# Rescheduling the last batch's residual reload in a hand-synchronised LayerNorm, windowed-attention and gated-FFN kernel

A Trainium2 kernel in raw Bass, reviewed for correctness before it was run.

## The reference

~~~python
import numpy as np
import jax
import jax.numpy as jnp
def _softmax(x, axis=-1):
    return jax.nn.softmax(x, axis=axis)
def _gelu(x):
    return jax.nn.gelu(x, approximate=True)
def _silu(x):
    return jax.nn.silu(x)
def _sigmoid(x):
    return jax.nn.sigmoid(x)
def _layernorm(x, axis=-1, eps=1e-05):
    m = jnp.mean(x, axis=axis, keepdims=True)
    v = jnp.var(x, axis=axis, keepdims=True)
    return (x - m) / jnp.sqrt(v + eps)
def _scatter_add(tgt, idx, src, axis=0):
    return tgt.at[idx].add(src)
def _segment_sum(src, seg, n):
    return jax.ops.segment_sum(src, seg, n)
kernel_name = 'mk_recurrent_d1_jaxref_r2_9a3359'
def setup_inputs(seed: int=0):
    np.random.seed(seed)
    _w = jnp.asarray
    def _L0_attn_setup():
        import jax, jax.numpy as jnp
        import numpy as np
        D_MODEL = 512
        N_HEADS = 16
        D_K = D_MODEL // N_HEADS
        WINDOW = 256
        NEG_INF = -1e+30
        key = jax.random.key(seed)
        ks = jax.random.split(key, 9)
        d = D_MODEL
        scale = 0.02
        return {'x': jax.random.normal(ks[0], (1, 1024, d), dtype=jnp.float32), 'Wq': jax.random.normal(ks[1], (d, d), dtype=jnp.float32) * scale, 'bq': jax.random.normal(ks[2], (d,), dtype=jnp.float32) * scale, 'Wk': jax.random.normal(ks[3], (d, d), dtype=jnp.float32) * scale, 'bk': jax.random.normal(ks[4], (d,), dtype=jnp.float32) * scale, 'Wv': jax.random.normal(ks[5], (d, d), dtype=jnp.float32) * scale, 'bv': jax.random.normal(ks[6], (d,), dtype=jnp.float32) * scale, 'Wo': jax.random.normal(ks[7], (d, d), dtype=jnp.float32) * scale, 'bo': jax.random.normal(ks[8], (d,), dtype=jnp.float32) * scale}
    _L0_attn_in = _L0_attn_setup()
    def _L0_ffn_setup():
        import jax, jax.numpy as jnp
        import numpy as np
        MAX_VAL = 100.0
        key = jax.random.key(seed)
        k1, k2, k3 = jax.random.split(key, 3)
        B, S, D_IN, D_OUT = (4, 4096, 512, 512)
        x = jax.random.normal(k1, (B, S, D_IN), dtype=jnp.float32)
        weights = jax.random.normal(k2, (D_OUT, D_IN), dtype=jnp.float32)
        scale = jnp.ones((D_OUT,), dtype=jnp.float32)
        bias = jax.random.normal(k3, (D_OUT,), dtype=jnp.float32)
        return {'x': x, 'weights': weights, 'scale': scale, 'bias': bias}
    _L0_ffn_in = _L0_ffn_setup()
    _d = {'L0_attn_x': _L0_attn_in['x'], 'L0_attn_Wq': _L0_attn_in['Wq'], 'L0_attn_bq': _L0_attn_in['bq'], 'L0_attn_Wk': _L0_attn_in['Wk'], 'L0_attn_bk': _L0_attn_in['bk'], 'L0_attn_Wv': _L0_attn_in['Wv'], 'L0_attn_bv': _L0_attn_in['bv'], 'L0_attn_Wo': _L0_attn_in['Wo'], 'L0_attn_bo': _L0_attn_in['bo'], 'L0_ffn_weights': _L0_ffn_in['weights'], 'L0_ffn_scale': _L0_ffn_in['scale'], 'L0_ffn_bias': _L0_ffn_in['bias']}
    _x0 = _d['L0_attn_x']
    _d['L0_attn_x'] = jax.random.normal(jax.random.fold_in(jax.random.key(seed), 1), (8, 1024, 512), dtype=_x0.dtype)
    del _x0
    return _d
def reference(L0_attn_x, L0_attn_Wq, L0_attn_bq, L0_attn_Wk, L0_attn_bk, L0_attn_Wv, L0_attn_bv, L0_attn_Wo, L0_attn_bo, L0_ffn_weights, L0_ffn_scale, L0_ffn_bias):
    def _L0_attn_ref(x, Wq, bq, Wk, bk, Wv, bv, Wo, bo):
        import jax, jax.numpy as jnp
        import numpy as np
        D_MODEL = 512
        N_HEADS = 16
        D_K = D_MODEL // N_HEADS
        WINDOW = 256
        NEG_INF = -1e+30
        B, L, D = x.shape
        H, dk, W = (N_HEADS, D_K, WINDOW)
        def proj(Wm, bm):
            y = jnp.einsum('bld,ed->ble', x, Wm) + bm
            return y.reshape(B, L, H, dk).transpose(0, 2, 1, 3)
        q = proj(Wq, bq)
        k = proj(Wk, bk)
        v = proj(Wv, bv)
        scores = jnp.einsum('bhid,bhjd->bhij', q, k) / jnp.sqrt(jnp.asarray(dk, x.dtype))
        if W < L:
            im = jnp.arange(L) % W
            tile_mask = im[:, None] >= im[None, :]
            scores = jnp.where(tile_mask, scores, NEG_INF)
        probs = jax.nn.softmax(scores, axis=-1)
        attn = jnp.einsum('bhij,bhjd->bhid', probs, v)
        out = attn.transpose(0, 2, 1, 3).reshape(B, L, D)
        out = jnp.einsum('bld,ed->ble', out, Wo) + bo
        return out
    def _L0_ffn_ref(x, weights, scale, bias):
        import jax, jax.numpy as jnp
        import numpy as np
        MAX_VAL = 100.0
        w = (weights >= 0.0).astype(x.dtype) * 2.0 - 1.0
        y = jnp.einsum('bsi,oi->bso', x, w)
        y = y * scale + bias
        y = jnp.clip(y, -MAX_VAL, MAX_VAL)
        return y
    x = L0_attn_x
    xn = _layernorm(x, axis=-1)
    s = _L0_attn_ref(xn, L0_attn_Wq, L0_attn_bq, L0_attn_Wk, L0_attn_bk, L0_attn_Wv, L0_attn_bv, L0_attn_Wo, L0_attn_bo)
    g = _silu(_L0_ffn_ref(xn, L0_ffn_weights, L0_ffn_scale, L0_ffn_bias))
    x = x + s * g
    return x
_drawn_inputs = setup_inputs
def setup_inputs(seed=0):
    import zlib
    import numpy as np
    out = dict(_drawn_inputs(seed))
    spreads = {'L0_ffn_scale': (1.0, 0.2)}
    factors = {'L0_attn_bq': 22.212, 'L0_attn_bk': 64.0, 'L0_ffn_bias': 3.253}
    for name, (base, spread) in spreads.items():
        noise = np.random.default_rng([zlib.crc32(name.encode()), seed]).standard_normal(out[name].shape)
        drawn = base * np.exp(spread * noise) if base else spread * noise
        out[name] = jnp.asarray(drawn.astype(out[name].dtype))
    for name, factor in factors.items():
        out[name] = (out[name] * factor).astype(out[name].dtype)
    return out
~~~

## The kernel before

This version deadlocked:

~~~text
DeadlockException: Deadlock detected!
simulate(): machine quiescent with 7 timeline(s) still parked — deadlock:
  core 0 I-13433: parked on SemWait { wait: SyncWait { sync_type: semaphore, id: 150, ant_name: Some("s_oh"), wait_mode: sem_ge_imm, wait_value: Some(64), wait_reg: None }, receive_overhead_ns: 12 }
  core 0 I-25534: parked on SemWait { wait: SyncWait { sync_type: semaphore, id: 157, ant_name: Some("s_f"), wait_mode: sem_ge_imm, wait_value: Some(59), wait_reg: None }, receive_overhead_ns: 11 }
  core 0 I-26743: parked on SemWait { wait: SyncWait { sync_type: semaphore, id: 109, ant_name: Some("s_r0"), wait_mode: sem_ge_imm, wait_value: Some(480), wait_reg: None }, receive_overhead_ns: 35 }
  core 0 I-26745: parked on DeviceAcquire { device: Engine { engine: Pool, component: WAIT_STAGE }, role: OTHER, parts: DeviceParts { mask: 65535, mode: 0 } }
  core 0 I-26747: parked on DeviceAcquire { device: Engine { engine: Pool, component: WAIT_STAGE }, role: OTHER, parts: DeviceParts { mask: 65535, mode: 0 } }
  core 0 I-28475: parked on SemWait { wait: SyncWait { sync_type: semaphore, id: 111, ant_name: Some("s_o0"), wait_mode: sem_ge_imm, wait_value: Some(464), wait_reg: None }, receive_overhead_ns: 0 }
  core 0 I-28510: parked on SemWait { wait: SyncWait { sync_type: semaphore, id: 97, ant_name: Some("barrier_Pool_Activation_PE_DVE_SP_release"), wait_mode: sem_ge_imm, wait_value: Some(1), wait_reg: None }, receive_overhead_ns: 4 }
  Core 0: SP waits for an instruction of its own.
[cut]
~~~

~~~python
from contextlib import ExitStack
import numpy as np
import concourse.bass as bass
from concourse import mybir
P = 128
B, L, D = 8, 1024, 512
H, DK = 16, 32
NG = 4
NT = 8
NQS = 2
GN = B * NG
NU = GN * NQS
NTILE = B * NT
SW = 32.0
SQ = SW / (DK ** 0.5)
SS = 1.0 / (SW * SW)
EPS = 1e-5
MAXV = 100.0
BIGM = 32768.0
NPT = 8
NSLOT = 6
ALU = mybir.AluOpType
ACT = mybir.ActivationFunctionType
F32 = mybir.dt.float32
F16 = mybir.dt.float16
BF16 = mybir.dt.bfloat16
I32 = mybir.dt.int32
T_TILES = []
T_FIRST = {}
for _n in range(NU):
    for _kb in range(4 * (_n % NQS) + 4):
        _w = 512 - max(0, P * (_kb - 4 * (_n % NQS)))
        _heads = max(h for h in (1, 2, 4) if h * _w <= 512)
        T_FIRST[_n, _kb] = len(T_TILES)
        T_TILES += [(_n, _kb, _w, range(j, j + _heads)) for j in range(0, 4, _heads)]
S_SLOT, S_BEFORE = [], []
_used, _at = {}, 0
for _i in range(NU * 16):
    _wide = 4 * ((_i // 16) % NQS) + (_i % 16) // 4 + 1 > 4
    _at = (_at + _at % 2) % 4 if _wide else _at
    _banks = (_at, _at + 1) if _wide else (_at,)
    S_SLOT.append(_at)
    S_BEFORE.append(max((_used[k] for k in _banks if k in _used), default=-1))
    _used.update({k: _i for k in _banks})
    _at = (_at + len(_banks)) % 4
def units(n):
    return 12 * (n // 2) + 4 * (n % 2)
def wish(kind, a, b):
    if kind == "x":
        return (-3.0 if b < 4 else -2.6) + 0.01 * b if a == 0 else 4 * a - 1.9 + 0.1 * b
    if kind == "qk":
        return (-2.8, -2.7, -2.2, -2.1)[b] if a == 0 else a - 0.92 + 0.2 * b
    if kind == "v":
        return -1.9 + 0.1 * b if a == 0 else 4 * a - 1.1 + 0.2 * b
    if kind == "f":
        return 4 * a + 4.5 + (0.32 if a < B - 2 else 0.25) * b if a < B - 1 else 4 * a + 2.5 + 0.21 * b
    if kind == "o":
        return wish("f", a, b) + 0.2 if a < B - 1 else (4 * a + 4.0 if b < 4 else 4 * a + 4.8) + 0.1 * b
    if kind == "sh":
        return a // 2 + (0.31 if a % 2 == 0 else 0.945)
    return a // 2 + (0.54 if a % 2 == 0 else 1.05)
FILL = {"x": 0.009, "qk": 0.047, "v": 0.047, "f": 0.032, "o": 0.047, "sh": 0.004, "sw": 0.009}
TAKE = {"x": 0.032, "qk": 0.032, "v": 0.02, "f": 0.02, "o": 0.02, "sh": 0.008, "sw": 0.016}
URGENT = ("sh", "sw")
PJ = {}
_todo = sorted((wish(k, a, b), (k, a, b)) for k, na, nb in (
    ("x", B, NT), ("qk", GN, 4), ("v", B, NT), ("f", B, NT), ("o", B, NT), ("sh", NU, 1), ("sw", NU, 1))
    for a in range(na) for b in range(nb))
_free = -9.0
while _todo:
    _now = max(_free, _todo[0][0])
    _pick = next((x for x in _todo[:24] if x[0] <= _now + 0.01 and x[1][0] in URGENT), _todo[0])
    _todo.remove(_pick)
    PJ[_pick[1]] = max(_now, _pick[0])
    _free = PJ[_pick[1]] + FILL[_pick[1][0]] + TAKE[_pick[1][0]]
def at_xt(b, t):
    return PJ["x", b, t]
def at_qk(gn, o):
    return PJ["qk", gn, o]
def at_v(b, t):
    return PJ["v", b, t]
def at_f(b, t):
    return PJ["f", b, t]
def at_o(b, t):
    return PJ["o", b, t]
def at_sh(m):
    return PJ["sh", m, 0]
def at_sw(n):
    return PJ["sw", n, 0]
def at_s(i):
    m, k = divmod(i, 16)
    return m // 2 + (0.3 * k / 16 if m % 2 == 0 else 0.3 + 0.65 * k / 16)
def at_t(n, kb):
    first = max(n // 2 + (0.5 if n % 2 == 0 else 1.08), at_sh(n) + 0.06)
    return first + (0.2 * kb / 4 if n % 2 == 0 else 0.38 * kb / 8)
def at_norm(n):
    return at_t(n, 4 if n % 2 == 0 else 8) + 0.07
def at_r(i):
    return max(PJ["o", i // NT, i % NT] + 0.07, PJ["f", i // NT, i % NT] + 0.25)
def in_time(*strands):
    heads = [[next(s, None), s] for s in strands]
    while True:
        now = min((h[0] for h in heads if h[0] is not None), default=None)
        if now is None:
            return
        for h in heads:
            if h[0] == now:
                h[0] = next(h[1], None)
                break
def in_turn(*strands):
    heads = [[next(s, None), s] for s in strands]
    while True:
        head = min((h for h in heads if h[0] is not None), key=lambda h: h[0][0], default=None)
        if head is None:
            return
        yield head[0][0]
        head[0] = next(head[1], None)
        while head[0] is not None and not head[0][1]:
            yield head[0][0]
            head[0] = next(head[1], None)
class Line:
    def __init__(self, eng):
        self.eng, self.met = eng, {}
    def wait_ge(self, sem, value):
        if value > self.met.get(id(sem), 0):
            self.met[id(sem)] = value
            self.eng.wait_ge(sem, value)
def build(nc, x, wqT, wkT, wvT, woT, wfT, bqk_in, bv, bo, fsc, fbi, idf, idh, mq, mk, zrow, out):
    ctx = ExitStack()
    with ctx:
        def sb(name, shape, dt):
            return ctx.enter_context(nc.sbuf_tensor(name, shape, dt))
        def pb(name, shape, dt):
            return ctx.enter_context(nc.psum_tensor(name, shape, dt))
        def sm(name):
            return ctx.enter_context(nc.semaphore(name))
        Wh = {k: sb(f"wh_{k}", [P, 4, D], F16) for k in "qkvo"}
        Wl = {k: sb(f"wl_{k}", [P, 4, D], F16) for k in "qkvo"}
        Wf = sb("wf", [P, 4, D], F16)
        xTh = [sb(f"xTh{i}", [P, 4, L], F16) for i in range(2)]
        xTl = [sb(f"xTl{i}", [P, 4, L], F16) for i in range(2)]
        Q4 = [sb(f"Q4_{i}", [P, 4, L], F16) for i in range(2)]
        K4 = [sb(f"K4_{i}", [P, 4, L], F16) for i in range(2)]
        sgh = [sb(f"sgh{i}", [P, L], F16) for i in range(2)]
        sgl = [sb(f"sgl{i}", [P, L], F16) for i in range(2)]
        V = sb("V", [P, NSLOT, NT, P], F32)
        PT = sb("PT", [P, NPT, 512], F32)
        Onh = sb("Onh", [P, NSLOT, L], F16)
        Onl = sb("Onl", [P, NSLOT, L], F16)
        xs = sb("xs", [P, NT, D], F32)
        xr = [sb(f"xr{i}", [P, D], F32) for i in range(2)]
        Y = sb("Y", [P, D], F32)
        E = sb("E", [P, D], F32)
        Z = sb("Z", [P, D], F32)
        U = sb("U", [P, D], F32)
        T1 = sb("T1", [P, D], F32)
        Sw = sb("Sw", [P, 4, P], F32)
        Rsb = sb("Rsb", [P, 512], F32)
        Tn = sb("Tn", [P, 512], F32)
        bvb = sb("bvb", [P, D], F32)
        bob = sb("bob", [P, D], F32)
        fsb = sb("fsb", [P, D], F32)
        fbb = sb("fbb", [P, D], F32)
        identf = sb("identf", [P, P], F32)
        identh = sb("identh", [P, P], F16)
        bqk0 = sb("bqk0", [P, 2, NG], F32)
        bqk = sb("bqk", [P, 2, NG], F32)
        st6 = sb("st6", [P, NT, 6], F32)
        mv = sb("mv", [P, NT, 2], F32)
        rs = sb("rs", [P, 3, NT], F32)
        junk = sb("junk", [P, 2, L], BF16)
        a16 = sb("a16", [P, 2, 16], F16)
        sums = sb("sums", [P, 2, 16], F32)
        rsum = sb("rsum", [P, 2, 16], F32)
        cT = sb("cT", [16, 2, P], F16)
        pS = [pb(f"pS{i}", [P, 1024], F32) for i in range(2)]
        pT = [pb(f"pT{i}", [P, 512], F32) for i in range(2)]
        pO = pb("pO", [P, 512], F32)
        pJ = pb("pJ", [P, 512], F32)
        pJc = pJ[0:16, 0:64].bitcast(F16)
        s_id, s_const = sm("s_id"), sm("s_const")
        s_w = {k: sm(f"s_w{k}") for k in "qkvfo"}
        s_x = [sm(f"s_x{i}") for i in range(2)]
        s_r = [sm(f"s_r{i}") for i in range(2)]
        s_o = [sm(f"s_o{i}") for i in range(2)]
        s_q0 = [sm(f"s_q0{i}") for i in range(2)]
        s_qd = [sm(f"s_qd{i}") for i in range(2)]
        s_cd = [sm(f"s_cd{i}") for i in range(2)]
        s_wh, s_wl, s_sg, s_b = sm("s_wh"), sm("s_wl"), sm("s_sg"), sm("s_b")
        s_xt, s_qk, s_vp, s_fp, s_op = sm("s_xt"), sm("s_qk"), sm("s_vp"), sm("s_fp"), sm("s_op")
        s_sh, s_swt = sm("s_sh"), sm("s_swt")
        s_xh, s_xl, s_qh, s_ql, s_v = sm("s_xh"), sm("s_xl"), sm("s_qh"), sm("s_ql"), sm("s_v")
        s_ct, s_R, s_y1, s_t1 = sm("s_ct"), sm("s_R"), sm("s_y1"), sm("s_t1")
        s_lv, s_ln = sm("s_lv"), sm("s_ln")
        s_S, s_a, s_se, s_T, s_p, s_pv = sm("s_S"), sm("s_a"), sm("s_se"), sm("s_T"), sm("s_p"), sm("s_pv")
        s_rs, s_sw, s_dv, s_oh, s_ol = sm("s_rs"), sm("s_sw"), sm("s_dv"), sm("s_oh"), sm("s_ol")
        s_y2, s_g, s_e, s_u, s_t2, s_f = sm("s_y2"), sm("s_g"), sm("s_e"), sm("s_u"), sm("s_t2"), sm("s_f")
        x_view = x.rearrange("b (w t r) d -> b t w r d", w=4, t=NT)
        x_rows = x.rearrange("b (w t r) d -> b w r t d", w=4, t=NT)
        o_view = out.rearrange("b (w t r) d -> b t w r d", w=4, t=NT)
        WKEYS = "qkvfo"
        wsrc = {"q": wqT, "k": wkT, "v": wvT, "f": wfT, "o": woT}
        w_split = {"q": 4, "k": 8, "v": 12, "o": 16}
        def w_stage(key):
            i = WKEYS.index(key)
            return PT[:, 4 * (i % 2):4 * (i % 2) + 4, :]
        def x_loaded(b, t):
            return (s_x[1], 64) if b == 0 and t >= 4 else (s_x[0], 64 * (b + 1))
        def ln_steps(b, late):
            return 0 if (b, late) == (0, False) else 23 if b == 0 else 46 + 31 * (b - 1)
        def placed(gn, which, half):
            if gn == 0 and half == 0:
                return s_q0[which], (13, 12)[which] * 16
            return s_qd[which], (13, 12)[which] * 16 * (gn + 1)
        def v_parts(b):
            g = 0
            while g < NG:
                s = (NG * b + g) % NSLOT
                n = min(NG - g, NSLOT - s)
                yield g, s, n
                g += n
        block = ctx.enter_context(nc.Block())
        @block.tensor
        def _(e):
            ln = Line(e)
            bank = [None, 0]
            def bank_free():
                if bank[0] is not None:
                    ln.wait_ge(bank[0], bank[1])
            def product(when, terms, sem):
                for n, (a, b_) in enumerate(terms):
                    if n > 0 and n % 4 == 0:
                        yield when + 0.0035 * n, False
                    ins = e.matmul(pJ[:, :], a, b_, start=n == 0, stop=n == len(terms) - 1)
                ins.then_inc(sem, 1)
            def transpose_x():
                for b in range(B):
                    for t in range(NT):
                        yield at_xt(b, t), True
                        ln.wait_ge(s_id, 16)
                        ln.wait_ge(s_ln, b * NT + t + 1)
                        bank_free()
                        for c in range(4):
                            ins = e.transpose(pJ[:, c * P:(c + 1) * P], xs[:, t, c * P:(c + 1) * P], identf[:, :])
                        ins.then_inc(s_xt, 1)
                        bank[:] = s_xl, b * NT + t + 1
            def project_qk():
                for gn in range(GN):
                    for o in range(4):
                        yield at_qk(gn, o), True
                        b, g = divmod(gn, NG)
                        which, half = o % 2, o // 2
                        key, d = "qk"[which], b % 2
                        cs = slice(half * 512, half * 512 + 512)
                        ln.wait_ge(s_wh, w_split[key])
                        ln.wait_ge(s_wl, w_split[key])
                        ln.wait_ge(s_xh, b * NT + 4 * half + 4)
                        ln.wait_ge(s_xl, b * NT + 4 * half + 4)
                        bank_free()
                        terms = []
                        for c in range(4):
                            wh, wl = Wh[key][:, c, g * P:(g + 1) * P], Wl[key][:, c, g * P:(g + 1) * P]
                            terms += [(wh, xTh[d][:, c, cs]), (wl, xTh[d][:, c, cs]), (wh, xTl[d][:, c, cs])]
                        bank[:] = s_ql, 4 * gn + o + 1
                        yield from product(at_qk(gn, o), terms, s_qk)
            def project_v():
                for b in range(B):
                    for t in range(NT):
                        yield at_v(b, t), True
                        d, ts = b % 2, slice(t * P, (t + 1) * P)
                        ln.wait_ge(s_wh, w_split["v"])
                        ln.wait_ge(s_wl, w_split["v"])
                        ln.wait_ge(s_xl, b * NT + t + 1)
                        bank_free()
                        terms = []
                        for c in range(4):
                            terms += [(xTh[d][:, c, ts], Wh["v"][:, c, :]), (xTh[d][:, c, ts], Wl["v"][:, c, :]),
                                      (xTl[d][:, c, ts], Wh["v"][:, c, :])]
                        bank[:] = s_v, b * NT + t + 1
                        yield from product(at_v(b, t), terms, s_vp)
            def project_f():
                for b in range(B):
                    for t in range(NT):
                        yield at_f(b, t), True
                        d, ts = b % 2, slice(t * P, (t + 1) * P)
                        ln.wait_ge(s_sg, 2)
                        ln.wait_ge(s_xl, b * NT + t + 1)
                        bank_free()
                        terms = []
                        for c in range(4):
                            terms += [(xTh[d][:, c, ts], Wf[:, c, :]), (xTl[d][:, c, ts], Wf[:, c, :])]
                        bank[:] = s_y1, b * NT + t + 1
                        yield from product(at_f(b, t), terms, s_fp)
            def project_o():
                for b in range(B):
                    for t in range(NT):
                        yield at_o(b, t), True
                        ts = slice(t * P, (t + 1) * P)
                        unit = 8 * b + 6 + t // 4
                        ln.wait_ge(s_wh, w_split["o"])
                        ln.wait_ge(s_wl, w_split["o"])
                        ln.wait_ge(s_oh, unit + 1)
                        ln.wait_ge(s_ol, unit + 1)
                        bank_free()
                        terms = []
                        for g in range(NG):
                            n = (NG * b + g) % NSLOT
                            terms += [(Onh[:, n, ts], Wh["o"][:, g, :]), (Onh[:, n, ts], Wl["o"][:, g, :]),
                                      (Onl[:, n, ts], Wh["o"][:, g, :])]
                        bank[:] = s_t1, b * NT + t + 1
                        yield from product(at_o(b, t), terms, s_op)
            def transpose_shifts():
                for m in range(NU):
                    yield at_sh(m), True
                    ln.wait_ge(s_const, 16 * 22)
                    ln.wait_ge(s_a, 16 * m + 16)
                    bank_free()
                    e.transpose(pJc, a16[:, m % 2, :], identh[:, :]).then_inc(s_sh, 1)
                    bank[:] = s_ct, m + 1
            def transpose_sums():
                for n in range(NU):
                    yield at_sw(n), True
                    ln.wait_ge(s_id, 16)
                    ln.wait_ge(s_sw, n + 1)
                    bank_free()
                    for qi in range(4):
                        ins = e.transpose(pJ[:, qi * P:(qi + 1) * P], Sw[:, qi, :], identf[:, :])
                    ins.then_inc(s_swt, 1)
                    bank[:] = s_R, n + 1
            def scores():
                for i in range(NU * 16):
                    yield at_s(i)
                    m, k = divmod(i, 16)
                    gn, qs = divmod(m, NQS)
                    qi, j = divmod(k, 4)
                    u, qb = gn % 2, 4 * qs + qi
                    base = 512 * (S_SLOT[i] % 2)
                    slot = pS[S_SLOT[i] // 2]
                    qc = slice(qb * P, qb * P + P)
                    for which in range(2):
                        for half in range(qs + 1):
                            ln.wait_ge(*placed(gn, which, half))
                    ln.wait_ge(s_se, S_BEFORE[i] + 1)
                    for k0 in range(0, qb * P, 512):
                        k1 = min(k0 + 512, qb * P)
                        e.matmul(slot[:, base + k0:base + k1], Q4[u][0:96, j, qc], K4[u][0:96, j, k0:k1],
                                 start=True, stop=True)
                    e.matmul(slot[:, base + qb * P:base + qb * P + P], Q4[u][:, j, qc], K4[u][:, j, qc],
                             start=True, stop=True).then_inc(s_S, 1)
            def scores_t():
                for i, (n, kb, width, heads) in enumerate(T_TILES):
                    yield at_t(n, kb) + 0.004 * (heads[0] // len(heads))
                    gn, qs = divmod(n, NQS)
                    u, slot = gn % 2, pT[i % 2]
                    kc = slice(kb * P, kb * P + P)
                    end = 512 * qs + 512
                    ln.wait_ge(s_cd[n % 2], 64 * (n // 2 + 1))
                    ln.wait_ge(s_p, i - 1)
                    for k, j in enumerate(heads):
                        at, q0 = k * width, end - width
                        ins = None
                        if kb >= 4 * qs:
                            ins = e.matmul(slot[:, at:at + P], K4[u][:, j, kc], Q4[u][:, j, q0:q0 + P],
                                           start=True, stop=True)
                            at, q0 = at + P, q0 + P
                        if q0 < end:
                            ins = e.matmul(slot[:, at:at + end - q0], K4[u][0:97, j, kc], Q4[u][0:97, j, q0:end],
                                           start=True, stop=True)
                    ins.then_inc(s_T, 1)
            def outputs():
                for n in range(NU):
                    gn, qs = divmod(n, NQS)
                    s, b, nkb = gn % NSLOT, gn // NG, 4 * qs + 4
                    for kb in range(nkb):
                        yield at_t(n, kb + 1) + 0.02
                        first = T_FIRST[n, kb]
                        width, heads = T_TILES[first][2], len(T_TILES[first][3])
                        ln.wait_ge(s_v, b * NT + kb + 1)
                        if kb == 0:
                            ln.wait_ge(s_dv, n)
                        ln.wait_ge(s_p, first + 4 // heads)
                        for j in range(4):
                            i, k = first + j // heads, j % heads
                            ins = e.matmul(pO[32 * j:32 * j + 32, 512 - width:512], V[:, s, kb, 32 * j:32 * j + 32],
                                           PT[:, i % NPT, k * width:k * width + width], start=kb == 0,
                                           stop=kb == nkb - 1)
                        ins.then_inc(s_pv, 1)
            in_time(in_turn(transpose_x(), project_qk(), project_v(), project_f(), project_o(), transpose_shifts(),
                            transpose_sums()), scores(), scores_t(), outputs())
        @block.scalar
        def _(e):
            ln = Line(e)
            def split_weights():
                for key in "qkvo":
                    yield {"q": -4.0, "k": -3.99, "v": -2.42, "o": -2.25}[key]
                    ln.wait_ge(s_w[key], 16)
                    for h in range(4):
                        e.activation(Wh[key][:, h, :], w_stage(key)[:, h, :], ACT.Copy,
                                     scale=SQ if key == "q" else SW).then_inc(s_wh, 1)
            def stage_qk():
                for gn in range(GN):
                    for o in range(4):
                        yield at_qk(gn, o) + 0.05
                        which, half = o % 2, o // 2
                        cs = slice(half * 512, half * 512 + 512)
                        ln.wait_ge(s_b, 2)
                        if gn > 0:
                            ln.wait_ge(*placed(gn - 1, which, half))
                        ln.wait_ge(s_qk, 4 * gn + o + 1)
                        e.activation(sgh[which][:, cs], pJ[:, :], ACT.Identity,
                                     bias=bqk[:, which, gn % NG:gn % NG + 1]).then_inc(s_qh, 1)
            def row_sums():
                for i in range(NU * 16):
                    yield at_s(i) + 0.045
                    m, k = divmod(i, 16)
                    qi, j = divmod(k, 4)
                    par, col, width = m % 2, 4 * j + qi, (4 * (m % NQS) + qi + 1) * P
                    base = 512 * (S_SLOT[i] % 2)
                    slot = pS[S_SLOT[i] // 2][:, base:base + width]
                    ln.wait_ge(s_rs, m - 1)
                    ln.wait_ge(s_a, i + 1)
                    e.activation(slot, slot, ACT.Exp, bias=a16[:, par, col:col + 1], scale=SS,
                                 accum_out=sums[:, par, col:col + 1]).then_inc(s_se, 1)
            def probabilities():
                for i, (n, kb, width, heads) in enumerate(T_TILES):
                    yield at_t(n, kb) + 0.004 * (heads[0] // len(heads)) + 0.006
                    cols = width * len(heads)
                    if i >= NPT:
                        n0, kb0, _, heads0 = T_TILES[i - NPT]
                        ln.wait_ge(s_pv, units(n0) + kb0 + 1)
                    ln.wait_ge(s_T, i + 1)
                    e.activation(PT[:, i % NPT, 0:cols], pT[i % 2][:, 0:cols], ACT.Exp, scale=SS).then_inc(s_p, 1)
            def gates():
                for i in range(NTILE):
                    yield at_f(*divmod(i, NT)) + 0.075
                    ln.wait_ge(s_g, 7 * i + 1)
                    e.activation(E[:, :], E[:, :], ACT.Exp, scale=-1.0).then_inc(s_e, 1)
            in_time(split_weights(), stage_qk(), row_sums(), probabilities(), gates())
        @block.vector
        def _(e):
            ln = Line(e)
            def constants():
                yield -3.9
                ln.wait_ge(s_const, 16 * 22)
                e.tensor_scalar(bqk[:, 0, :], bqk0[:, 0, :], SQ, None, ALU.mult).then_inc(s_b, 1)
                e.tensor_scalar(bqk[:, 1, :], bqk0[:, 1, :], SW, None, ALU.mult).then_inc(s_b, 1)
            def split_weights():
                for key in WKEYS:
                    yield (-3.05, -3.04, -2.4, -2.3, -2.2)[WKEYS.index(key)]
                    src = w_stage(key)
                    ln.wait_ge(s_w[key], 16)
                    if key == "f":
                        e.tensor_scalar(src, src, 0.0, 2.0, ALU.is_ge, ALU.mult).then_inc(s_sg, 1)
                        ln.wait_ge(s_sg, 1)
                        e.tensor_scalar(Wf[:, :, :], src, -1.0, None, ALU.add).then_inc(s_sg, 1)
                        continue
                    for h in range(4):
                        ln.wait_ge(s_wh, w_split[key] - 3 + h)
                        e.scalar_tensor_tensor(Wl[key][:, h, :], src[:, h, :], SQ if key == "q" else SW,
                                               Wh[key][:, h, :], ALU.mult, ALU.subtract).then_inc(s_wl, 1)
            def layer_norm():
                for b, late, ts in [(0, False, range(4)), (0, True, range(4, NT))] + [
                        (b, False, range(NT)) for b in range(1, B)]:
                    t0 = ts[0]
                    base = (-3.6, -3.3)[late] if b == 0 else 4 * b - 3.0
                    v, y, z = (rs[:, k, t0:t0 + len(ts)] for k in range(3))
                    var = mv[:, t0:t0 + len(ts), 1]
                    n = ln_steps(b, late)
                    for t in ts:
                        yield base + 0.07 * (t - t0) if b else base
                        ln.wait_ge(*x_loaded(b, t))
                        ln.wait_ge(s_lv, n)
                        e.bn_stats(st6[:, t, :], xs[:, t, :]).then_inc(s_lv, 1)
                        n += 1
                        ln.wait_ge(s_lv, n)
                        e.bn_aggr(mv[:, t, :], st6[:, t, :]).then_inc(s_lv, 1)
                        n += 1
                    if b:
                        yield base + 0.07 * 8
                    ln.wait_ge(s_lv, n)
                    e.tensor_scalar(v, var, EPS, None, ALU.add).then_inc(s_lv, 1)
                    ln.wait_ge(s_lv, n + 1)
                    e.tensor_scalar(z.bitcast(I32), v.bitcast(I32), 1, None,
                                    ALU.logical_shift_right).then_inc(s_lv, 1)
                    ln.wait_ge(s_lv, n + 2)
                    e.tensor_scalar(y.bitcast(I32), z.bitcast(I32), -1.0, 1597463007.0, ALU.mult,
                                    ALU.add).then_inc(s_lv, 1)
                    n += 3
                    for _ in range(3):
                        ln.wait_ge(s_lv, n)
                        e.tensor_tensor(z, y, y, ALU.mult).then_inc(s_lv, 1)
                        ln.wait_ge(s_lv, n + 1)
                        e.tensor_tensor(z, z, v, ALU.mult).then_inc(s_lv, 1)
                        ln.wait_ge(s_lv, n + 2)
                        e.tensor_scalar(z, z, -0.5, 1.5, ALU.mult, ALU.add).then_inc(s_lv, 1)
                        ln.wait_ge(s_lv, n + 3)
                        e.tensor_tensor(y, y, z, ALU.mult).then_inc(s_lv, 1)
                        n += 4
                    for t in ts:
                        if b:
                            yield base + 0.07 * 8 + 0.04 * (t + 1)
                        ln.wait_ge(s_lv, n)
                        e.tensor_scalar(xs[:, t, :], xs[:, t, :], mv[:, t, 0:1], rs[:, 1, t:t + 1], ALU.subtract,
                                        ALU.mult).then_inc(s_ln, 1)
            def take_xt():
                for b in range(B):
                    for t in range(NT):
                        yield at_xt(b, t) + 0.01
                        i, d = b * NT + t, b % 2
                        hi = xTh[d][:, :, t * P:(t + 1) * P]
                        lo = xTl[d][:, :, t * P:(t + 1) * P]
                        src = pJ[:, :].rearrange("p (c q) -> p c q", c=4)
                        if b > 1:
                            ln.wait_ge(s_fp, i - 2 * NT + 1)
                        ln.wait_ge(s_xt, i + 1)
                        e.tensor_copy(hi, src).then_inc(s_xh, 1)
                        ln.wait_ge(s_xh, i + 1)
                        e.tensor_tensor(lo, src, hi, ALU.subtract).then_inc(s_xl, 1)
            def stage_qk():
                for gn in range(GN):
                    for o in range(4):
                        yield at_qk(gn, o) + 0.06
                        which, half = o % 2, o // 2
                        cs = slice(half * 512, half * 512 + 512)
                        if gn > 0:
                            ln.wait_ge(*placed(gn - 1, which, half))
                        ln.wait_ge(s_qh, 4 * gn + o + 1)
                        e.scalar_tensor_tensor(sgl[which][:, cs], pJ[:, :], bqk[:, which, gn % NG:gn % NG + 1],
                                               sgh[which][:, cs], ALU.add, ALU.subtract).then_inc(s_ql, 1)
            def store_v():
                for b in range(B):
                    for t in range(NT):
                        yield at_v(b, t) + 0.05
                        ln.wait_ge(s_vp, b * NT + t + 1)
                        for g, s, n in v_parts(b):
                            old = NG * b + g + n - 1 - NSLOT
                            if old >= 0:
                                ln.wait_ge(s_pv, 12 * old + 12)
                            cols = slice(g * P, (g + n) * P)
                            ins = e.scalar_tensor_tensor(
                                V[:, s:s + n, t, :], pJ[:, cols].rearrange("p (n q) -> p n q", n=n), 1.0 / SW,
                                bvb[:, cols].rearrange("p (n q) -> p n q", n=n), ALU.mult, ALU.add)
                        ins.then_inc(s_v, 1)
            def shifts():
                for i in range(NU * 16):
                    yield at_s(i) + 0.02
                    m, k = divmod(i, 16)
                    qi, j = divmod(k, 4)
                    par, col, width = m % 2, 4 * j + qi, (4 * (m % NQS) + qi + 1) * P
                    base = 512 * (S_SLOT[i] % 2)
                    ln.wait_ge(s_sh, m - 1)
                    ln.wait_ge(s_a, i - 1)
                    ln.wait_ge(s_S, i + 1)
                    e.tensor_scalar(junk[:, i % 2, 0:width], pS[S_SLOT[i] // 2][:, base:base + width], -SS, 3e38,
                                    ALU.mult, ALU.min, accum_out=a16[:, par, col:col + 1]).then_inc(s_a, 1)
            def shift_rows():
                for m in range(NU):
                    yield at_sh(m) + 0.004
                    ln.wait_ge(s_cd[m % 2], 64 * (m // 2))
                    ln.wait_ge(s_sh, m + 1)
                    e.tensor_copy(cT[:, m % 2, :], pJc).then_inc(s_ct, 1)
            def inverse_sums():
                for n in range(NU):
                    par = n % 2
                    sv = rsum[:, par, :].rearrange("p (j q o) -> p q j o", j=4, o=1)
                    yield at_sw(n) - 0.03
                    ln.wait_ge(s_se, 16 * n + 16)
                    ln.wait_ge(s_sw, n - 1)
                    e.reciprocal(rsum[:, par, :], sums[:, par, :]).then_inc(s_rs, 1)
                    ln.wait_ge(s_rs, n + 1)
                    ln.wait_ge(s_swt, n)
                    e.tensor_copy(Sw[:, :, :].rearrange("p q (j r) -> p q j r", j=4),
                                  sv.broadcast_to([P, 4, 4, 32])).then_inc(s_sw, 1)
                    yield at_sw(n) + 0.01
                    ln.wait_ge(s_dv, n)
                    ln.wait_ge(s_swt, n + 1)
                    e.tensor_scalar(Rsb[:, :], pJ[:, :], SW, None, ALU.mult).then_inc(s_R, 1)
            def normalise():
                for n in range(NU):
                    gn, qs = divmod(n, NQS)
                    s, cs = gn % NSLOT, slice(qs * 512, qs * 512 + 512)
                    yield at_norm(n)
                    ln.wait_ge(s_R, n + 1)
                    ln.wait_ge(s_ol, n)
                    ln.wait_ge(s_pv, units(n + 1))
                    e.tensor_tensor(Tn[:, :], pO[:, :], Rsb[:, :], ALU.mult).then_inc(s_dv, 1)
                    yield at_norm(n) + 0.01
                    if gn >= NSLOT:
                        ln.wait_ge(s_op, (gn - NSLOT) // NG * NT + 4 * qs + 4)
                    ln.wait_ge(s_dv, n + 1)
                    e.tensor_copy(Onh[:, s, cs], Tn[:, :]).then_inc(s_oh, 1)
            def gates():
                for i in range(NTILE):
                    f0 = at_f(*divmod(i, NT))
                    yield f0 + 0.035
                    ln.wait_ge(s_const, 16 * 22)
                    ln.wait_ge(s_u, 4 * i)
                    ln.wait_ge(s_fp, i + 1)
                    e.tensor_tensor(Y[:, :], pJ[:, :], fsb[:, :], ALU.mult).then_inc(s_y1, 1)
                    yield f0 + 0.068
                    ln.wait_ge(s_y2, i + 1)
                    e.tensor_scalar(E[:, :], Y[:, :], MAXV, -87.0, ALU.min, ALU.max).then_inc(s_g, 1)
                    e.tensor_scalar(Y[:, :], Y[:, :], MAXV, -MAXV, ALU.min, ALU.max).then_inc(s_g, 1)
                    yield f0 + 0.09
                    ln.wait_ge(s_e, i + 1)
                    e.tensor_scalar(E[:, :], E[:, :], 1.0, None, ALU.add).then_inc(s_g, 1)
                    ln.wait_ge(s_g, 7 * i + 3)
                    e.tensor_scalar(Z[:, :].bitcast(I32), E[:, :].bitcast(I32), -1.0, 2129859011.0, ALU.mult,
                                    ALU.add).then_inc(s_g, 1)
                    for k in range(3):
                        yield f0 + 0.13 + 0.04 * k
                        ln.wait_ge(s_u, 4 * i + k + 1)
                        e.scalar_tensor_tensor(Z[:, :], U[:, :], 2.0 if k else -2.0, Z[:, :], ALU.add,
                                               ALU.mult).then_inc(s_g, 1)
            def results():
                for i in range(NTILE):
                    yield at_o(*divmod(i, NT)) + 0.05
                    ln.wait_ge(s_f, i)
                    ln.wait_ge(s_op, i + 1)
                    e.scalar_tensor_tensor(T1[:, :], pJ[:, :], -SS, bob[:, :], ALU.mult,
                                           ALU.subtract).then_inc(s_t1, 1)
            in_time(constants(), split_weights(), layer_norm(), take_xt(), stage_qk(), store_v(), shifts(),
                    shift_rows(), inverse_sums(), normalise(), gates(), results())
        @block.gpsimd
        def _(e):
            ln = Line(e)
            def low_outputs():
                for n in range(NU):
                    gn, qs = divmod(n, NQS)
                    s, cs = gn % NSLOT, slice(qs * 512, qs * 512 + 512)
                    yield at_norm(n) + 0.02
                    ln.wait_ge(s_oh, n + 1)
                    e.tensor_tensor(Onl[:, s, cs], Tn[:, :], Onh[:, s, cs], ALU.subtract).then_inc(s_ol, 1)
            def gates():
                for i in range(NTILE):
                    b, t = divmod(i, NT)
                    f0 = at_f(b, t)
                    G = xs[:, t, :] if b == B - 1 else U[:, :]
                    yield f0 + 0.05
                    ln.wait_ge(s_y1, i + 1)
                    e.tensor_tensor(Y[:, :], Y[:, :], fbb[:, :], ALU.add).then_inc(s_y2, 1)
                    for k in range(3):
                        yield f0 + 0.11 + 0.04 * k
                        if k == 0:
                            ln.wait_ge(s_t2, min(i, (B - 1) * NT))
                            ln.wait_ge(s_u, 4 * i)
                        ln.wait_ge(s_g, 7 * i + 4 + k)
                        e.tensor_tensor(U[:, :], E[:, :], Z[:, :], ALU.mult).then_inc(s_u, 1)
                    yield f0 + 0.23
                    ln.wait_ge(s_xt, i + 1)
                    ln.wait_ge(s_g, 7 * i + 7)
                    e.tensor_tensor(G, Y[:, :], Z[:, :], ALU.mult).then_inc(s_u, 1)
            def results():
                for i in range(NTILE):
                    b, t = divmod(i, NT)
                    G = xs[:, t, :] if b == B - 1 else U[:, :]
                    yield at_r(i)
                    ln.wait_ge(s_u, 4 * i + 4)
                    ln.wait_ge(s_t1, i + 1)
                    e.tensor_tensor(T1[:, :], T1[:, :], G, ALU.mult).then_inc(s_t2, 1)
                    ln.wait_ge(s_t2, i + 1)
                    ln.wait_ge(s_r[i % 2], 16 * (i // 2 + 1))
                    e.tensor_tensor(xr[i % 2][:, :], T1[:, :], xr[i % 2][:, :], ALU.add).then_inc(s_f, 1)
            in_time(low_outputs(), gates(), results())
        @block.sync
        def _(e):
            ln = Line(e)
            def load_x():
                for b, h in [(0, 0), (0, 1)] + [(b, 0) for b in range(1, B)]:
                    ts = slice(4 * h, 4 * h + 4) if b == 0 else slice(0, NT)
                    yield (-4.0, -3.95)[h] if b == 0 else at_xt(b - 1, NT - 1) + 0.05
                    ln.wait_ge(s_xt, b * NT)
                    for w in range(4):
                        e.dma_start(xs[32 * w:32 * w + 32, ts, :], x_rows[b, w, :, ts, :]).then_inc(s_x[h], 16)
            def load_weights():
                for i, key in enumerate(WKEYS):
                    yield (-3.98, -3.97, -3.02, -3.01, -2.38)[i]
                    if i > 1:
                        ln.wait_ge(s_wl, (4, 8, 12)[i - 2])
                    e.dma_start(w_stage(key), wsrc[key]).then_inc(s_w[key], 16)
            def constants():
                yield -4.1
                e.dma_start(identf[:, :], idf).then_inc(s_id, 16)
                yield -3.965
                e.dma_start(identh[:, :], idh).then_inc(s_const, 16)
                e.dma_start(bqk0[:, :, :], bqk_in).then_inc(s_const, 16)
                for t, v in ((bvb, bv), (bob, bo), (fsb, fsc), (fbb, fbi)):
                    e.dma_start(t[:, :], v.rearrange("(a d) -> a d", a=1).broadcast_to([P, D])).then_inc(s_const, 16)
                for i in range(2):
                    for j in range(4):
                        e.dma_start(Q4[i][96:128, j, :], mq).then_inc(s_const, 16)
                        e.dma_start(K4[i][96:128, j, :], mk).then_inc(s_const, 16)
            def place_qk():
                for gn in range(GN):
                    for which, halves in (((0, (0,)), (1, (0,)), (0, (1,)), (1, (1,))) if gn == 0 else
                                          ((0, (0, 1)), (1, (0, 1)))):
                        yield at_qk(gn, 2 * halves[-1] + which) + 0.08
                        dst = (Q4, K4)[which][gn % 2]
                        cs = slice(512 * halves[0], 512 * halves[-1] + 512)
                        sem = s_q0[which] if halves == (0,) else s_qd[which]
                        ln.wait_ge(s_const, 16 * 22)
                        if gn > 1:
                            ln.wait_ge(s_S, 32 * (gn - 1))
                            ln.wait_ge(s_T, T_FIRST[2 * (gn - 1), 0])
                        for h in halves:
                            ln.wait_ge(s_qh, 4 * gn + 2 * h + which + 1)
                            ln.wait_ge(s_ql, 4 * gn + 2 * h + which + 1)
                        for r, part in enumerate((sgh, sgl, sgh) if which == 0 else (sgh, sgh, sgl)):
                            for j in range(4):
                                e.dma_start(dst[32 * r:32 * r + 32, j, cs],
                                            part[which][32 * j:32 * j + 32, cs]).then_inc(sem, 16)
                        if which == 0:
                            e.dma_start(dst[96:97, :, cs], zrow[:, :, cs]).then_inc(sem, 16)
            def shift_rows():
                for m in range(NU):
                    yield at_sh(m) + 0.008
                    gn, qs = divmod(m, NQS)
                    ln.wait_ge(s_ct, m + 1)
                    for j in range(4):
                        e.dma_start(Q4[gn % 2][96:97, j, qs * 512:qs * 512 + 512],
                                    cT[4 * j:4 * j + 4, m % 2, :]).then_inc(s_cd[m % 2], 16)
            def reload_x():
                for i in range(NTILE):
                    yield at_f(*divmod(i, NT)) - 0.02 if i // NT < B - 1 else at_o(*divmod(i, NT)) - 0.1
                    ln.wait_ge(s_o[i % 2], 16 * (i // 2))
                    e.dma_start(xr[i % 2][:, :], x_view[i // NT, i % NT]).then_inc(s_r[i % 2], 16)
            def results():
                for i in range(NTILE):
                    yield at_r(i) + 0.055
                    ln.wait_ge(s_f, i + 1)
                    e.dma_start(o_view[i // NT, i % NT], xr[i % 2][:, :]).then_inc(s_o[i % 2], 16)
            in_time(load_x(), load_weights(), constants(), place_qk(), shift_rows(), reload_x(), results())
            e.wait_ge(s_o[0], 16 * NTILE // 2)
            e.wait_ge(s_o[1], 16 * NTILE // 2)
def kernel(L0_attn_x, L0_attn_Wq, L0_attn_bq, L0_attn_Wk, L0_attn_bk, L0_attn_Wv, L0_attn_bv, L0_attn_Wo,
           L0_attn_bo, L0_ffn_weights, L0_ffn_scale, L0_ffn_bias):
    import concourse.bacc as bacc
    from concourse.bass_utils import run_bass_kernel_spmd
    def wt(w):
        return np.ascontiguousarray(np.asarray(w).T.reshape(4, P, D).transpose(1, 0, 2))
    r = np.arange(L) % 32
    c = np.arange(31)
    mq = np.zeros((32, L), np.float16)
    mk = np.zeros((32, L), np.float16)
    mq[1:] = np.where(c[:, None] == r[None, :], BIGM, 0.0)
    mk[1:] = np.where(c[:, None] < r[None, :], -BIGM, 0.0)
    mk[0] = SW * SW
    named = {
        "x": np.ascontiguousarray(L0_attn_x),
        "wqT": wt(L0_attn_Wq), "wkT": wt(L0_attn_Wk), "wvT": wt(L0_attn_Wv), "woT": wt(L0_attn_Wo),
        "wfT": wt(L0_ffn_weights),
        "bqk": np.ascontiguousarray(np.stack([np.asarray(v).reshape(NG, P).T for v in (L0_attn_bq, L0_attn_bk)], 1)),
        "bv": np.ascontiguousarray(L0_attn_bv), "bo": np.ascontiguousarray(L0_attn_bo),
        "fsc": np.ascontiguousarray(L0_ffn_scale), "fbi": np.ascontiguousarray(L0_ffn_bias),
        "idf": np.eye(P, dtype=np.float32), "idh": np.eye(P, dtype=np.float16),
        "mq": mq, "mk": mk, "zrow": np.zeros((1, 4, L), np.float16),
    }
    nc = bacc.Bacc("TRN2", target_bir_lowering=False, num_devices=1, dynamic_dma_scratch_size=1024)
    arrays, args = {}, []
    for name, a in named.items():
        arrays[f"in_{name}"] = a
        args.append(nc.dram_tensor(f"in_{name}", a.shape, mybir.dt.from_np(a.dtype), kind="ExternalInput").ap())
    out = nc.dram_tensor("out_0", (B, L, D), F32, kind="ExternalOutput").ap()
    build(nc, *args, out)
    res = run_bass_kernel_spmd(nc, [arrays], core_ids=[0])
    return res.results[0]["out_0"]
~~~

## The change

The kernel merges per-engine strands by planned times, so each engine's program order comes from the `yield` values and all cross-engine order comes from explicit semaphores. The residual rows are loaded again into the two `xr` buffers before the final add and are stored from the same buffers. For the last batch, the change plans each reload just before its add, at `at_r(i) - 0.01`. The sync queue then issues the store that frees a buffer before the reload that fills it again.

~~~diff
--- before.py
+++ after.py
@@ -720,9 +720,9 @@
                         e.dma_start(Q4[gn % 2][96:97, j, qs * 512:qs * 512 + 512],
                                     cT[4 * j:4 * j + 4, m % 2, :]).then_inc(s_cd[m % 2], 16)
             def reload_x():
                 for i in range(NTILE):
-                    yield at_f(*divmod(i, NT)) - 0.02 if i // NT < B - 1 else at_o(*divmod(i, NT)) - 0.1
+                    yield at_f(*divmod(i, NT)) - 0.02 if i // NT < B - 1 else at_r(i) - 0.01
                     ln.wait_ge(s_o[i % 2], 16 * (i // 2))
                     e.dma_start(xr[i % 2][:, :], x_view[i // NT, i % NT]).then_inc(s_r[i % 2], 16)
             def results():
                 for i in range(NTILE):
~~~

## The check

The check is the build for the chip, then a run in the instruction-level simulator with its race detector on. The run must end, and the outputs must be finite and agree with the reference within bounds. The ways it can end:

A. it passes
B. a data race: two accesses to the same memory (SBUF, PSUM or DRAM) that nothing orders, a PSUM bank conflict among them
C. a semaphore race: a wait that different increments can meet, or an increment or clear that is not ordered with a wait and can change what the wait sees
D. deadlock or hang: instructions wait on each other for ever, whether the build finds the cycle, the simulator stops, or the run times out
E. NaN or inf turns up in an output or on the way
F. wrong values: finite, but they differ from the reference by more than the check allows
G. a read of memory that was never written or still holds another tile's data, or an access out of bounds
H. the build refuses the kernel: no space, an operand or instruction that the hardware rules do not allow, or a check of the builder such as low-precision accumulation
I. the chip stops the program with an error

## The review, before the run

**The old stop.** SP was parked on `s_o0 >= 464`. That is `reload_x` for i=58 (16*29), which needs store 56. The reload stood at `at_o(58) - 0.1`, about `at_o(56) + 0.1`. Store 56 stands at `at_r(56) + 0.055`, about `at_o(56) + 0.125`. SP therefore waited for a DMA that came later in its own queue. Pool (`s_r0 >= 480`), DVE (`s_f >= 59`) and PE (`s_oh >= 64`) all hung from that wait.

**New SP order, the place that deserves the least trust.** Reload i must follow store i-2, so `at_r(i) - 0.01 > at_r(i-2) + 0.055` is needed, a gap of 0.065.
- `PJ` spaces "o" entries by at least 0.047+0.02, so 0.134 over two tiles. "f" entries give at least 0.104 over two. The `max` in `at_r` keeps at least 0.104, which is enough.
- With the wishes, the queue reads reload 56 (about 32.08), store 56, reload 57, store 57, reload 58 and so on.
- i=56 and 57 need stores 54 and 55, planned near 30.3 and 30.6, far earlier.

**Does a later reload block anything?** Of the other SP work, only `shift_rows` m=63 (about 31.95) can now come ahead of reload 56.
- It needs `s_ct >= 64`, from the DVE copy at `at_sh(63) + 0.004`.
- That copy precedes DVE `results` 57 (about 32.16), the first DVE item that needs `s_f >= 57` and so reload 56. No cycle.
- Pool `results(i)` at `at_r(i)` waits `s_r[i % 2]` for 16*(i//2+1). Its reload is placed 0.01 earlier, and the SP stores ahead of that reload need only earlier `s_f` values.

**The tail the old run never reached.**
- DVE `results` 59 gets `s_f` 59 from Pool 58.
- `normalise(63)` needs `s_R` 64, `s_ol` 63, `s_pv` 384 = `units(64)` and `s_op` 56. All come from work placed before PE's wait for tile 60.
- Pool `low_outputs(63)` then gives `s_ol` 64, and PE's o(7,4) needs `s_oh` and `s_ol` 64 plus `s_t1` 60.
- Tiles 60 to 63 repeat the same chain. Reload 62 needs 496, which is store 60, planned 0.135 earlier.
- The final waits are 512 on each `s_o`: 32 stores of 16.

**Buffers and races.**
- `xr`: reload waits `s_o`, Pool's add waits `s_r`, store waits `s_f`. At most one DMA is in flight per semaphore, so no 16 can be made of mixed completions.
- `T1`: DVE waits `s_f >= i`; Pool waits `s_t1`.
- `xs` as G for batch 7: written after `s_xt >= i + 1`, and nothing reloads it afterwards.
- `U`: `min(i, (B - 1) * NT)` is right, since batch 7 no longer reads `U` in `results`.
- `Y`, `E`, `Z`: seven `s_g` and four `s_u` per tile match every wait.
- `pJ`: each fill waits on the last reader through `bank_free`. `pS`, `pT`, `pO` and `pJ` use 4+2+1+1 = 8 banks, guarded by `s_se`, `s_p`, `s_dv` and the bank record.
- `Q4` row 96: zero row under `s_qd`, shift row after `s_a` and `s_ct`, read by `scores_t` after `s_cd`. Counts are 13 and 12 DMAs per group; `s_const` is 22.
- `Onh`/`Onl` slots wait for the right batch's `s_op`; V slots wait `s_pv >= 12 * old + 12`.

**Numerics.** Nothing changes here. `T1` holds -(o+bo) and G holds -silu, so their product has the right sign. Hi/lo fp16 splits, the mask rows and the Newton steps (the first turns Z negative, the next use +2) check out. E is capped at exp(87), so the reciprocal seed stays finite and normal.

**Build.** Shapes and operands are untouched, and the earlier version was already built and simulated almost to the end.

The residual risk is a race reported only when the run completes, or an ordering slip in the last tiles.

A 0.86, B 0.04, C 0.01, D 0.04, E 0.01, F 0.02, G 0.01, H 0.005, I 0.005

Forecast: A

## The result

The version passed the check. It also gave the right result on a Trainium2 chip.

## Why

The two versions differ only in where `reload_x` is planned for the last batch. The earlier one stopped and this one ran to its end with correct output, so that position was the whole obstacle.

**What stopped before.** SP was parked on `s_o0` at 464, which is `ln.wait_ge(s_o[i % 2], 16 * (i // 2))` at i=58 (16*29). The 29th increment comes from store 56.
- In SP's merged order, reload 58 stood at `at_o(58) - 0.1`, about 32.1 by the wishes. Store 56 stood at `at_r(56) + 0.055`, about 32.125. The waiter came first in the same queue as its holder.
- Pool was parked on `s_r0` at 480, which is reload 58's own increment.
- DVE was parked on `s_f` at 59, from Pool's add 58.
- PE was parked on `s_oh` at 64, from `normalise(63)`, which follows `results` 59 in DVE order.

**Why the new position holds.** Reload i must lie after store i-2 in SP order, and before store i.
- The first bound is `at_r(i) - 0.01 > at_r(i-2) + 0.055`, a gap of 0.065. `FILL` plus `TAKE` spaces "o" entries by at least 0.067 and "f" entries by at least 0.052, so two tiles give at least 0.134 and 0.104. The `max` in `at_r` cannot shrink that below 0.104.
- The second bound holds because -0.01 is below +0.055. A reload planned after its own store would hang as well: the store waits on `s_f`, Pool's add waits on `s_r`, and the reload would stand behind the store (not run).
- The first two reloads of the batch need only stores 54 and 55, planned well before.

**Moving the reload later blocks nothing new.** `shift_rows` for m=63 can now precede reload 56 on SP. It needs `s_ct`, fed by a DVE copy planned near 31.95. Pool's result 56, the first instruction that waits for reload 56, is planned near 32.1, and the DVE steps that depend on it (late gate steps of tile 63 through Pool's queue, then `results` 57 through `s_f`) stand after the copy.

**The buffers.** `xr[i % 2]` goes round a closed loop. The reload waits on `s_o`, Pool's add on `ln.wait_ge(s_r[i % 2], 16 * (i // 2 + 1))`, and the store on `ln.wait_ge(s_f, i + 1)`. `s_o[i % 2]` and `s_r[i % 2]` each have at most one DMA in flight, so 16 completions cannot be mixed from two. Dropping the `s_o` wait would have removed the hang at the price of a reload overwriting rows not yet stored (not run).

DVE rewrites `T1` only after `ln.wait_ge(s_f, i)`. In the last batch G lives in `xs`, guarded by `ln.wait_ge(s_xt, i + 1)`. `U` is then released by `min(i, (B - 1) * NT)`, since no later result reads it.

**The tail.** After Pool's add 58 the chain runs on to `normalise(63)`, `low_outputs(63)` and the last four output tiles. The final waits are 512 on each `s_o`, which is 32 stores of 16.

**Numerics.** The change touches no value. `T1` holds -(o+bo) and the Newton steps leave Z at -1/E, so the product has the reference's sign. The check and the chip run both accepted the output.

**Not settled.** The pass does not show how far each planned time could move, nor which of the other guards are needed. No run with a guard removed is shown.

## On a chip

A simulator pass shows one modelled timing; on silicon the PSUM page of the Trainium skill says that two engines in one bank and quadrant at the same time are not arbitrated, raise an error and mostly give wrong data, so the semaphores that guard PSUM must hold under the chip's own timing too. Here a Trainium2 run gave the right result, which closes the question for that run; other timings rest on the waits in the code.

## The review in hindsight

The forecast was right. The deciding step was the inequality "`at_r(i) - 0.01 > at_r(i-2) + 0.055` is needed, a gap of 0.065", closed with the `FILL` and `TAKE` spacings instead of the wishes alone. That covers every tile, because the spacing is a floor of the planner and survives any delay it adds.

The second useful step was asking what the later reload might now sit behind, and finding `shift_rows` m=63 and its independence of reload 56. The third was following the tail that the earlier run never reached.

One small gap: the review lists the order "store 56, reload 57, store 57, reload 58" but does not state the upper bound, that a reload must also precede its own store. The chosen offset meets it by 0.065.

## What to carry to other kernels

When one in-order queue both frees and refills a buffer, the refill must stand after the store that frees it, or its wait blocks the very instruction it waits for. The wait itself should stay wherever the store and the refill may ride different queues or DMA engines, since queue order alone does not make the store's read finish before the refill writes there. If planned times set that order, prove it from the planner's minimum spacing, and check both ends: after the freeing store and before any instruction of that queue that depends on the refill. After moving an item in a queue, list what now stands ahead of it and check that none of that depends on it.
